# A change to a kernel

A Trainium2 kernel in raw Bass. Each change is traced through the code before it is run; then its result is given, and at the end why.

## The inputs

The reference program's inputs, by name, type and shape:

~~~text
L0_attn_hidden_states: float32 [8, 256, 256]
L0_attn_Wi: float32 [256, 256]
L0_attn_Wf: float32 [256, 256]
L0_attn_Wg: float32 [256, 256]
L0_attn_g_norm_weight: float32 [256]
L0_attn_Wo: float32 [256, 256]
L0_ffn_gate_w: float32 [8, 256]
L0_ffn_router_bias: float32 [8]
L0_ffn_W1: float32 [8, 256, 176]
L0_ffn_W3: float32 [8, 256, 176]
L0_ffn_W2: float32 [8, 176, 256]
L0_ffn_sw1: float32 [352, 256]
L0_ffn_sw3: float32 [352, 256]
L0_ffn_sw2: float32 [256, 352]
L1_attn_Wq: float32 [256, 256]
L1_attn_bq: float32 [256]
L1_attn_Wk: float32 [256, 256]
L1_attn_bk: float32 [256]
L1_attn_Wv: float32 [256, 256]
L1_attn_bv: float32 [256]
L1_attn_Wo: float32 [256, 256]
L1_attn_bo: float32 [256]
L1_ffn_gate_w: float32 [256, 16]
L1_ffn_expert_bias: float32 [16]
L1_ffn_shared_gate_w: float32 [256, 128]
L1_ffn_shared_up_w: float32 [256, 128]
L1_ffn_shared_down_w: float32 [128, 256]
L1_ffn_experts_gate_up: float32 [16, 256, 256]
L1_ffn_experts_down: float32 [16, 128, 256]
~~~

## The kernel

This version passes the check below. Parts that the changes do not touch are left out, as marked.

~~~python
import numpy as np
import concourse.bass as bass
from concourse import mybir
from contextlib import ExitStack
F32 = mybir.dt.float32
F16 = mybir.dt.float16
I32 = mybir.dt.int32
ALU = mybir.AluOpType
ACT = mybir.ActivationFunctionType
AX = mybir.AxisListType
P = 128
D = 256
KD = D // P
R = 8
B, S = 8, 256
BT = S // P
T = B * S
NTT = T // P
GT = 4
NG = NTT // GT
GW = GT * P
EPS = 1e-5
HEADS = 4
HD = D // HEADS
SCORE_SCALE = 0.5
BIG = 1.0e30
class Moe:
    def __init__(self, experts, hidden, shared):
        self.E, self.H, self.SH = experts, hidden, shared
        self.TILES = -(-(2 * T // P + experts - 1) // R) * R
        self.KH = [min(P, hidden - k) for k in range(0, hidden, P)]
        self.KS = [min(P, shared - k) for k in range(0, shared, P)]
MOE0 = Moe(8, 176, 352)
MOE1 = Moe(16, 128, 128)
MAXE = 16
def macaron_kernel(nc, a, out):
    ctx = ExitStack()
    with ctx:
        def sb(name, shape, dt=F32):
            return ctx.enter_context(nc.sbuf_tensor(name, shape, dt))
        def sem(name):
            return ctx.enter_context(nc.semaphore(name))
        X = sb("X", [P, NTT, D])
        XT = sb("XT", [P, KD, T])
        XN = sb("XN", [P, NTT, D])
        ident = sb("ident", [P, P])
        ones = sb("ones", [P, P])
        ones16 = sb("ones16", [P, P], F16)
        before16 = sb("before16", [P, P], F16)
        iota = sb("iota", [P, P])
        tokens16 = sb("tokens16", [P, NTT], F16)
        spare = sb("spare", [P, MOE1.TILES])
        epsc = sb("epsc", [P, 1])
        w13_at = sb("w13", [P, KD * MOE1.E * 2 * MOE1.H])
        w2_at = sb("w2", [P, MOE1.E * D])
        LAYERS = {}
        for n, m in (("f0", MOE0), ("f1", MOE1)):
            w2 = w2_at[:, :].rearrange("p (k e d) -> p k e d", k=len(m.KH), e=m.E)
            LAYERS[n] = dict(
                m=m,
                router=sb(n + "_router", [P, KD, m.E]),
                bias=sb(n + "_bias", [P, m.E]),
                w13=w13_at[:, 0:KD * m.E * 2 * m.H].rearrange("p (k e h) -> p k e h", k=KD, e=m.E),
                w2=[w2[0:kp, k] for k, kp in enumerate(m.KH)],
                s1=sb(n + "_s1", [P, KD, m.SH]),
                s3=sb(n + "_s3", [P, KD, m.SH]),
                s2=sb(n + "_s2", [P, len(m.KS), D]),
            )
        hw = {n: sb("h_" + n, [P, KD, D]) for n in ("wf", "wi", "wg", "wo")}
        hnorm = sb("h_norm", [P, KD])
        aw = {n: sb("a_" + n, [P, KD, D]) for n in ("wq", "wk", "wv", "wo")}
        abq = sb("a_bq", [P, KD])
        abk = sb("a_bk", [P, KD])
        abv = sb("a_bv", [P, D])
        abo = sb("a_bo", [P, D])
        st = sb("st", [P, NTT, 6])
        mv = sb("mv", [P, NTT, 2])
        sd = sb("sd", [P, NTT])
        rs = sb("rs", [P, NTT])
        zeros = sb("zeros", [P, D])
        wts = sb("wts", [P, 2, NTT])
        slots = sb("slots", [P, 2, NTT], I32)
        ARENA = 14400
        arena = sb("arena", [P, ARENA])
        class Carve:
            def __init__(self):
                self.at = 0
            def __call__(self, *shape, dt=F32, parts=P):
                size = 1
                for s in shape:
                    size *= s
                cols = -(-size * (2 if dt == F16 else 4) // 4)
                ap = arena[0:parts, self.at:self.at + cols]
                self.at += cols
                assert self.at <= ARENA, self.at
                if dt != F32:
                    ap = ap.bitcast(dt)
                if len(shape) == 1:
                    return ap
                names = "abcd"[:len(shape)]
                return ap.rearrange(f"p ({' '.join(names)}) -> p {' '.join(names)}",
                                    **{n: s for n, s in zip(names[1:], shape[1:])})
        c = Carve()
# ... lines 104 to 125 left out
        f_tok16 = [c(NTT, 48, dt=F16) for _ in range(2)]
        f_ge = c(48, MAXE, parts=1)
        marks_end, c.at = c.at, shared_at
        xs = [c(D) for _ in range(R)]
        xsT = [c(KD, P) for _ in range(2)]
        sg = [c(176) for _ in range(2)]
        hh = [c(176) for _ in range(2)]
        hT = [c(2, P) for _ in range(2)]
        ys = [c(D) for _ in range(R)]
# ... lines 135 to 139 left out
        f_rows = c(48, dt=I32)
        f_eidf = c(48, parts=1)
        f_eid = c(48, dt=I32, parts=1)
        f_sg = [c(GW) for _ in range(2)]
        f_HT = [c(3, GW) for _ in range(3)]
# ... lines 145 to 168 left out
        bank = [ctx.enter_context(nc.psum_tensor(f"bank{i}", [P, 512], F32)) for i in range(8)]
        x_rows = nc.dram_tensor("slot_rows", (MOE1.TILES * P, D), F32, kind="Internal").ap()
        y_rows = {n: nc.dram_tensor(n + "_result_rows", (2 * T + L["m"].TILES * P, D), F32, kind="Internal").ap()
                  for n, L in LAYERS.items()}
        x_in = [sem(f"x_in{g}") for g in range(NG)]
        loads = {}
        order = [("const", [(ident, a["ident"]), (ones, a["ones"]), (ones16, a["ones16"]),
                            (before16, a["before16"]), (iota, a["iota"]),
                            (tokens16, a["tokens16"]), (spare, a["spare"])])]
        for n in ("f0", "h", "f1", "a"):
            if n in LAYERS:
                L = LAYERS[n]
                order.append((n + "_router", [(L["router"], a[n + "_router"]), (L["bias"], a[n + "_bias"])]))
                order.append((n + "_shared", [(L["s1"], a[n + "_s1"]), (L["s3"], a[n + "_s3"]), (L["s2"], a[n + "_s2"])]))
                k0 = 0
                w2 = []
                for k, kp in enumerate(L["m"].KH):
                    w2.append((L["w2"][k], a[n + "_w2"][k0:k0 + kp]))
                    k0 += kp
                order.append((n + "_experts", [(L["w13"], a[n + "_w13"])] + w2))
            elif n == "h":
                order.append(("h", [(hw[k], a["h_" + k]) for k in hw] + [(hnorm, a["h_norm"])]))
            else:
                order.append(("a", [(aw[k], a["a_" + k]) for k in aw]
                              + [(abq, a["a_bq"]), (abk, a["a_bk"]), (abv, a["a_bv"]), (abo, a["a_bo"])]))
        for name, parts in order:
            loads[name] = (sem("in_" + name), 16 * len(parts))
        def load_now(eng, name):
            for dst, src in dict(order)[name]:
                full = dst[tuple(slice(None) for _ in dst.shape)]
                eng.dma_start(full, src).then_inc(loads[name][0], 16)
        def loaded(eng, name):
            eng.wait_ge(*loads[name])
        zero_q = sem("zero_q")
        eps_set = sem("eps_set")
        zeros_set = sem("zeros_set")
        rows_set = sem("rows_set")
        class Count:
            def __init__(self, of, start):
                self.sem, self.start = of, start
            def __call__(self, n):
                return self.sem, self.start + n
        made, left_at = {}, {}
        def count(name, total):
            if name not in made:
                made[name], left_at[name] = sem(name), 0
            got = Count(made[name], left_at[name])
            left_at[name] += total
            return got
        ROUTE_STEPS = 50
        def stage(number, kind, prev):
            totals = dict(stats=NTT, aggr=NG, stdev=NG, rstd=NG, xn=NTT, xT_psum=NTT, xT=NTT)
            mixes = kind in LAYERS
            lists = {}
            if mixes:
                m = LAYERS[kind]["m"]
                nk, tiles = len(m.KS), m.TILES
                totals |= dict(weighted1=NTT, combined1=NTT, slotted=1, rows_out=16 * 2 * NTT, rl_psum=NG, rl_copied=NG, lg_psum=NG, scored=1,
                               route=ROUTE_STEPS, both=1, pos_psum=1, marks=2, map_psum=1, rows=1, experts=1,
                               up=NG * nk, silu=NG * nk, hid=NG * nk, down=NTT, shared_added=NTT)
                totals |= {k: tiles for k in ("r_xT_psum", "r_xT", "r_up", "r_silu", "r_hid", "r_hT_psum",
                                              "r_hT", "r_down", "r_y")}
                lists = dict(row_in=(R, 16 * tiles // R), y_out=(R, 16 * tiles // R), y_in=(NG, 16 * (1 + KD)))
            elif kind == "h":
                totals |= {k: KD * NG for k in ("f_psum", "i_psum", "g_psum", "keep", "in_", "si", "sq", "t1",
                                                "t2", "scan", "gw", "so", "t3", "t")}
                totals |= dict(ms_psum=NG, ms=NG // 2, rms=NG // 2, o_psum=NTT)
            else:
                totals |= dict(q_psum=B, q=B * HEADS, k_psum=B, k=B * KD, xTb=B, v_psum=B, v=2 * B,
                               f_psum=B * HEADS, fT=B * KD, o_psum=B, bo=NG, exp=B * 2 * HEADS, pm=B * 2 * HEADS)
                totals |= {k: B * HEADS for k in ("s_psum", "mx", "nm", "ri", "pT_psum", "pT")}
            got = {k: count(k, n) for k, n in totals.items()}
            got |= {k: [count(f"{k}{q}", n) for q in range(copies)] for k, (copies, n) in lists.items()}
            got |= dict(kind=kind, prev=prev, mixes=mixes, before_attention=False, x_new=count(f"x_new{number % 2}", NTT))
            return got
        stages, prev = [], None
        for number, kind in enumerate(["f0", "h", "f0", "f1", "a", "f1"]):
            if prev is not None:
                prev["before_attention"] = kind == "a"
            prev = stage(number, kind, prev)
            stages.append(prev)
        out_stored = sem("out_stored")
        def known(j):
            return isinstance(j, int)
        def after(j, n):
            return not known(j) or j >= n
        def rounds(eng, tiles, body, more=0, ahead=None):
            ahead = ahead or (lambda j, n: None)
            ahead(0, 2 * R - 2)
            for j in range(2 * R - 2):
                body(j, j % R, j // R)
            with eng.Fori(1, tiles // R - 1) as i:
                ahead(R * i + R - 2, R)
                for u in range(R - 2, 2 * R - 2):
                    body(R * i + u, u % R, i + u // R)
            ahead(tiles - 2, 2)
            for j in range(tiles - 2, tiles + more):
                body(j, j % R, j // R)
        def sequences(eng, body):
            body(0, 0)
            body(1, 1)
            with eng.Fori(1, B // 2 - 1) as i:
                body(2 * i, 0)
                body(2 * i + 1, 1)
            body(B - 2, 0)
            body(B - 1, 1)
        def back(b, h, n):
            return (b, h - n) if h >= n else (b - 1, h - n + HEADS)
        block = ctx.enter_context(nc.Block())
        @block.sync
        def _(sp):
            x_dram = a["x"].rearrange("(g t p) d -> g p t d", g=NG, p=P)
            def load_x(g):
                sp.dma_start(X[:, g * GT:(g + 1) * GT, :], x_dram[g]).then_inc(x_in[g], 16)
            load_x(0)
            load_now(sp, "const")
            load_x(1)
            load_now(sp, "f0_router")
            load_x(2)
            load_x(3)
            load_now(sp, "f0_shared")
            for g in range(NG):
                sp.wait_ge(x_in[g], 16)
            sp.wait_ge(zeros_set, 1)
            sp.dma_start(x_rows.rearrange("(n p) d -> p n d", p=P),
                         zeros[:, :].unsqueeze(1).broadcast_to((P, MOE1.TILES, D))).then_inc(rows_set, 16)
            load_now(sp, "f0_experts")
            sp.wait_ge(*loads["f0_shared"])
            for name in ("h", "f1_router", "f1_shared", "a"):
                load_now(sp, name)
            for n, s in enumerate(stages):
                if not s["mixes"]:
                    continue
                tiles = LAYERS[s["kind"]]["m"].TILES
                sp.wait_ge(*s["rows_out"](16 * 2 * NTT))
                sp.wait_ge(*s["map_psum"](1))
                def load_rows(j, q, r):
                    if after(j, R):
                        sp.wait_ge(*s["r_xT_psum"](j - R + 1))
                    sp.dma_start(xs[q], x_rows[bass.ds(j * P, P), :]).then_inc(s["row_in"][q].sem, 16)
                rounds(sp, tiles, load_rows)
                for q in range(R):
                    sp.wait_ge(*s["y_out"][q](16 * tiles // R))
                sp.wait_ge(*s["up"](NG * len(LAYERS[s["kind"]]["m"].KS)))
                first = y_rows[s["kind"]][0:T, :].rearrange("(g t p) d -> g p t d", g=NG, p=P)
                second = y_rows[s["kind"]][T:2 * T, :].rearrange("(g t p) d -> g p t d", g=NG, p=P)
                for g in range(NG):
                    sp.dma_start(XN[:, g * GT:(g + 1) * GT, :], first[g]).then_inc(s["y_in"][g].sem, 16)
                    for k in range(KD):
                        sp.dma_start(XT[:, k, g * GW:(g + 1) * GW].rearrange("p (t d) -> p t d", t=GT),
                                     second[g][:, :, k * P:(k + 1) * P]).then_inc(s["y_in"][g].sem, 16)
                if s["kind"] == "f0" and stages[n + 1]["kind"] == "f1":
                    load_now(sp, "f1_experts")
            last = stages[-1]
            out_t = out.rearrange("(g t p) d -> g p t d", g=NG, p=P)
            for g in range(NG):
                sp.wait_ge(*last["x_new"](GT * (g + 1)))
                sp.dma_start(out_t[g], X[:, g * GT:(g + 1) * GT, :]).then_inc(out_stored, 16)
            sp.wait_ge(out_stored, 16 * NG)
        @block.gpsimd
        def _(pool):
            pool.memset(epsc[:, :], EPS).then_inc(eps_set, 1)
            pool.memset(zeros[:, :], 0.0).then_inc(zeros_set, 1)
            pool.wait_ge(rows_set, 16)
            def scatter(dst, idx, src, done):
                pool.indirect_dma_start(out=dst, out_offset=bass.IndirectOffsetOnAxis(ap=idx, axis=0),
                                        in_=src, in_offset=None).then_inc(done.sem, 16)
            def copy_sequence(s, b):
                pool.wait_ge(*s["xT"](BT * (b + 1)))
                if b >= 2:
                    pool.wait_ge(*s["v_psum"](b - 1))
                pool.tensor_copy(xTb[:, b % 2], XT[:, :, b * S:(b + 1) * S]).then_inc(s["xTb"].sem, 1)
            for n, s in enumerate(stages):
                if s["kind"] == "a":
                    for b in range(2, B):
                        copy_sequence(s, b)
                if not s["mixes"]:
                    continue
                tiles = LAYERS[s["kind"]]["m"].TILES
                pool.wait_ge(*s["slotted"](1))
                for i in range(NTT):
                    for k in range(2):
                        scatter(x_rows, slots[:, k, i:i + 1], XN[:, i, :], s["rows_out"])
                pool.wait_ge(*s["rows"](1))
                for j in range(tiles):
                    pool.wait_ge(*s["r_y"](j + 1))
                    scatter(y_rows[s["kind"]], f_rows[:, j:j + 1], ys[j % R], s["y_out"][j % R])
                pool.wait_ge(*s["shared_added"](NTT))
                for i in range(NTT):
                    if s["before_attention"] and i == 2 * GT:
                        for q in range(R):
                            pool.wait_ge(*s["y_out"][q](16 * tiles // R))
                        pool.memset(qz, 0.0).then_inc(zero_q, 1)
                        pool.memset(vz, 0.0).then_inc(zero_q, 1)
                    if s["before_attention"] and i == 3 * GT:
                        copy_sequence(stages[n + 1], 0)
                        copy_sequence(stages[n + 1], 1)
                    pool.wait_ge(*s["weighted1"](i + 1))
                    pool.tensor_tensor(X[:, i, :], XN[:, i, :], X[:, i, :], ALU.add).then_inc(s["combined1"].sem, 1)
        @block.scalar
        def _(act):
            act.wait_ge(eps_set, 1)
            def weight(s, g):
                if s is None or not s["mixes"]:
                    return
                act.wait_ge(*s["y_in"][g](16 * (1 + KD)))
                for i in range(GT * g, GT * (g + 1)):
                    act.activation(XN[:, i, :], XN[:, i, :], ACT.Copy,
                                   scale=wts[:, 0, i:i + 1]).then_inc(s["weighted1"].sem, 1)
            def stdev(s, g):
                act.wait_ge(*s["aggr"](g + 1))
                act.activation(sd[:, bass.ds(g * GT, GT)], mv[:, bass.ds(g * GT, GT), 1], ACT.Sqrt,
                               bias=epsc[:, :]).then_inc(s["stdev"].sem, 1)
            def copy_xT(s, g, t, banks=2):
                act.wait_ge(*s["xT_psum"](GT * g + t + 1))
                act.activation(XT[:, :, bass.ds((GT * g + t) * P, P)],
                               bank[t % banks][:, 0:D].rearrange("p (k n) -> p k n", k=KD),
                               ACT.Copy).then_inc(s["xT"].sem, 1)
            def mixture(s):
                L = LAYERS[s["kind"]]
                m = L["m"]
                nk = len(m.KS)
                def logits(g):
                    act.wait_ge(*s["rl_psum"](g + 1))
                    act.activation(lgT[0:m.E, :], bank[6][0:m.E, :], ACT.Copy).then_inc(s["rl_copied"].sem, 1)
                def shared_silu(first, end):
                    for n in range(first, end):
                        kp = m.KS[n % nk]
                        act.wait_ge(*s["up"](n + 1))
                        if n >= 2:
                            act.wait_ge(*s["hid"](n - 1))
                        act.activation(f_sg[n % 2][0:kp, :], bank[2 + n % 2][0:kp, :], ACT.Silu).then_inc(s["silu"].sem, 1)
                for g in range(NG):
                    weight(s["prev"], g)
                stdev(s, 0)
                stdev(s, 1)
                for g in range(NG):
                    for t in range(GT):
                        copy_xT(s, g, t)
                    if g + 2 < NG:
                        stdev(s, g + 2)
                    logits(g)
                act.wait_ge(*s["lg_psum"](NG))
                act.activation(f_score[:, 0:NTT * m.E], bank[7][:, 0:NTT * m.E], ACT.Sigmoid).then_inc(s["scored"].sem, 1)
                shared_silu(0, NG * nk)
                def xT(j, q, r):
                    act.wait_ge(*s["r_xT_psum"](j + 1))
                    if after(j, 2):
                        act.wait_ge(*s["r_up"](j - 1))
                    act.activation(xsT[q % 2], bank[q % 2][:, 0:D].rearrange("p (k n) -> p k n", k=KD),
                                   ACT.Copy).then_inc(s["r_xT"].sem, 1)
                def silu(j, q, r):
                    act.wait_ge(*s["r_up"](j + 1))
                    if after(j, 2):
                        act.wait_ge(*s["r_hid"](j - 1))
                    act.activation(sg[q % 2][:, 0:m.H], bank[2 + q % 2][:, 0:m.H], ACT.Silu).then_inc(s["r_silu"].sem, 1)
                def y(j, q, r):
                    act.wait_ge(*s["r_down"](j + 1))
                    if after(j, R):
                        act.wait_ge(*s["y_out"][q](16 * r))
                    act.activation(ys[q], bank[6 + q % 2][:, 0:D], ACT.Copy).then_inc(s["r_y"].sem, 1)
                def step(j, q, r):
                    if not known(j) or j < m.TILES:
                        silu(j, q, r)
                    if not known(j) or j + 2 < m.TILES:
                        xT(j + 2, (q + 2) % R, None)
                    if after(j, 2):
                        y(j - 2, (q - 2) % R, r if q >= 2 else r - 1)
                xT(0, 0, 0)
                xT(1, 1, 0)
                rounds(act, m.TILES, step, more=2)
            def recurrence(s):
                def first(g):
# ... lines 442 to 462 left out
                def mean_squares(half):
                    act.wait_ge(*s["ms_psum"](2 * half + 2))
                    act.activation(g_ms[:, 2 * GT * half:2 * GT * (half + 1)], bank[1][:, 2 * GT * half:2 * GT * (half + 1)],
                                   ACT.Sqrt, scale=1.0 / D, bias=epsc[:, :]).then_inc(s["ms"].sem, 1)
                def second(g):
                    for c in range(KD):
                        n = KD * g + c
                        act.wait_ge(*s["scan"](n + 1))
                        if g:
                            act.wait_ge(*s["t"](n - KD + 1))
                        act.activation(g_so[c], g_o[c], ACT.Sigmoid).then_inc(s["so"].sem, 1)
# ... lines 474 to 488 left out
                def copy_group(g):
                    for t in range(GT):
                        copy_xT(s, g, t, banks=1)
                def queries(b, side):
                    act.wait_ge(*s["q_psum"](b + 1))
                    for h in range(HEADS):
                        c, p = h // 2, h % 2
                        r = slice(p * HD, (p + 1) * HD)
                        act.activation(qz[r, side, h, :], bank[1][r, c * S:(c + 1) * S], ACT.Identity,
                                       bias=abq[r, c:c + 1]).then_inc(s["q"].sem, 1)
                def keys(b, side):
                    act.wait_ge(*s["k_psum"](b + 1))
                    for c in range(KD):
                        act.activation(kT[:, side, c, :], bank[1][:, c * S:(c + 1) * S], ACT.Identity,
                                       bias=abk[:, c:c + 1]).then_inc(s["k"].sem, 1)
                def exps(b, h):
                    n = HEADS * b + h
                    act.wait_ge(*s["nm"](n + 1))
                    if after(b, 1) or h >= 2:
                        act.wait_ge(*s["pT_psum"](n - 1))
                    for q in range(BT):
                        act.activation(pm[h % 2][:, q, :], bank[2 + h % 2][:, q * S:(q + 1) * S], ACT.Exp,
                                       scale=SCORE_SCALE, bias=nm[h % 2][:, q:q + 1],
                                       accum_out=sm[h % 2][:, q:q + 1]).then_inc(s["exp"].sem, 1)
                def copy_pT(b, h):
                    n = HEADS * b + h
                    act.wait_ge(*s["pT_psum"](n + 1))
                    if after(b, 1) or h >= 2:
                        act.wait_ge(*s["f_psum"](n - 1))
                    act.activation(pT[h % 2], bank[4 + h % 2][:, :].rearrange("p (k n) -> p k n", k=2),
                                   ACT.Copy).then_inc(s["pT"].sem, 1)
                def features(b, h, side):
                    act.wait_ge(*s["f_psum"](HEADS * b + h + 1))
                    act.activation(fT[:, side, h // 2, :], bank[6][:, (h // 2) * S:(h // 2 + 1) * S],
                                   ACT.Copy).then_inc(s["fT"].sem, 1)
# ... lines 524 to 564 left out
        def _(pe):
            loaded(pe, "const")
            def transpose_x(s, g, t, banks=2):
                i = GT * g + t
                pe.wait_ge(*s["xn"](i + 1))
                if i >= banks:
                    pe.wait_ge(*s["xT"](i - banks + 1))
                for k in range(KD):
                    last = pe.transpose(bank[t % banks][:, k * P:(k + 1) * P], XN[:, i, k * P:(k + 1) * P], ident[:, :])
                last.then_inc(s["xT_psum"].sem, 1)
            def mixture(s):
                L = LAYERS[s["kind"]]
                m = L["m"]
                E, nk = m.E, len(m.KS)
                def logits_back(g):
                    pe.wait_ge(*s["rl_copied"](g + 1))
                    for t in range(GT):
                        i = GT * g + t
                        last = pe.transpose(bank[7][:, i * E:(i + 1) * E], lgT[0:E, t * P:(t + 1) * P], ident[0:E, 0:E])
                    last.then_inc(s["lg_psum"].sem, 1)
                def logits(g):
                    pe.wait_ge(*s["xT"](GT * (g + 1)))
                    for k in range(KD):
                        last = pe.matmul(bank[6][0:E, :], L["router"][:, k, :], XT[:, k, g * GW:(g + 1) * GW],
                                         start=(k == 0), stop=(k == KD - 1))
                    last.then_inc(s["rl_psum"].sem, 1)
                def shared_up(first, end):
                    for n in range(first, end):
                        g, c = n // nk, n % nk
                        kp = m.KS[c]
                        if n >= 2:
                            pe.wait_ge(*s["hid"](n - 1))
                        for w, b in ((L["s1"], 2), (L["s3"], 4)):
                            for k in range(KD):
                                last = pe.matmul(bank[b + n % 2][0:kp, :], w[:, k, c * P:c * P + kp],
                                                 XT[:, k, g * GW:(g + 1) * GW], start=(k == 0), stop=(k == KD - 1))
                        last.then_inc(s["up"].sem, 1)
                def shared_down(g):
                    pe.wait_ge(*s["hid"](nk * (g + 1)))
                    for t in range(GT):
                        i = GT * g + t
                        if i >= 2:
                            pe.wait_ge(*s["shared_added"](i - 1))
                        for c, kp in enumerate(m.KS):
                            last = pe.matmul(bank[6 + i % 2][:, 0:D], f_HT[g % 3][0:kp, c, t * P:(t + 1) * P],
                                             L["s2"][0:kp, c, :], start=(c == 0), stop=(c == nk - 1))
                        last.then_inc(s["down"].sem, 1)
                def positions():
# ... lines 613 to 618 left out
                        last = pe.matmul(pos[:, (i + 1) * E:].rearrange("p (t e) -> p t e", e=E), ones16[:, :],
                                         marks[:, i * E:(i + 1) * E].unsqueeze(1).broadcast_to((P, n, E)),
                                         start=False, stop=(i == NTT - 1), skip_group_check=True)
                    last.then_inc(s["pos_psum"].sem, 1)
                def slot_tokens():
                    pe.wait_ge(*s["marks"](2))
                    for k in range(2):
                        for i in range(NTT):
                            last = pe.matmul(bank[1][:, k * m.TILES:(k + 1) * m.TILES], f_lo16[k][:, i, :],
                                             f_tok16[k][:, i, 0:m.TILES], start=(i == 0), stop=(i == NTT - 1))
                    last.then_inc(s["map_psum"].sem, 1)
                loaded(pe, s["kind"] + "_router")
                for g in range(NG):
                    for t in range(GT):
                        transpose_x(s, g, t)
                    if g:
                        logits_back(g - 1)
                    logits(g)
                logits_back(NG - 1)
                loaded(pe, s["kind"] + "_shared")
                shared_up(0, 2)
                positions()
                shared_up(2, 3 * nk)
                pe.wait_ge(*s["scored"](1))
                shared_down(0)
                slot_tokens()
                shared_up(3 * nk, 4 * nk)
                for g in range(1, NG):
                    shared_down(g)
                def xT(j, q, r):
                    pe.wait_ge(*s["row_in"][q](16 * (r + 1)))
                    if after(j, 2):
                        pe.wait_ge(*s["r_xT"](j - 1))
                    for k in range(KD):
                        last = pe.transpose(bank[q % 2][:, k * P:(k + 1) * P], xs[q][:, k * P:(k + 1) * P], ident[:, :])
                    last.then_inc(s["r_xT_psum"].sem, 1)
                held = {}
                def experts(j, n):
                    back = 2 if after(j, 2) else 0
                    _, held["e"] = nc.values_load_multi_w_load_instructions(
                        f_eid[0:1, bass.ds(j - back, n + back)], engines=(mybir.EngineType.PE,), min_val=0, max_val=E - 1,
                        skip_runtime_bounds_check_because="the vector engine has limited them to the experts")
                    held["first"] = j if known(j) else R - 2
                    held["back"] = back
                def expert(j, q, ago):
                    at = j - held["first"] if known(j) else (q + ago - held["first"]) % R - ago
                    return held["e"][at + held["back"]]
                def up(j, q, r):
                    e = expert(j, q, 0)
                    pe.wait_ge(*s["r_xT"](j + 1))
                    if after(j, 2):
                        pe.wait_ge(*s["r_hid"](j - 1))
                    for k in range(KD):
                        last = pe.matmul(bank[2 + q % 2][:, 0:2 * m.H], xsT[q % 2][:, k, :],
                                         L["w13"][:, k, bass.ds(e, 1), :], start=(k == 0), stop=(k == KD - 1))
                    last.then_inc(s["r_up"].sem, 1)
                def hid(j, q, r):
                    pe.wait_ge(*s["r_hid"](j + 1))
                    if after(j, 2):
                        pe.wait_ge(*s["r_hT"](j - 1))
                    for k, kp in enumerate(m.KH):
                        last = pe.transpose(bank[4 + q % 2][0:kp, k * P:(k + 1) * P],
                                            hh[q % 2][:, k * P:k * P + kp], ident[:, :])
                    last.then_inc(s["r_hT_psum"].sem, 1)
                def down(j, q, r):
                    e = expert(j, q, 2)
                    pe.wait_ge(*s["r_hT"](j + 1))
                    if after(j, 2):
                        pe.wait_ge(*s["r_y"](j - 1))
                    for k, kp in enumerate(m.KH):
                        last = pe.matmul(bank[6 + q % 2][:, 0:D], hT[q % 2][0:kp, k, :],
                                         L["w2"][k][:, bass.ds(e, 1), :], start=(k == 0), stop=(k == len(m.KH) - 1))
                    last.then_inc(s["r_down"].sem, 1)
                def step(j, q, r):
                    if not known(j) or j < m.TILES:
                        up(j, q, r)
                    if not known(j) or j + 2 < m.TILES:
                        xT(j + 2, (q + 2) % R, r if q < R - 2 else r + 1)
                    if after(j, 1) and (not known(j) or j - 1 < m.TILES):
                        hid(j - 1, (q - 1) % R, None)
                    if after(j, 2):
                        down(j - 2, (q - 2) % R, None)
                loaded(pe, s["kind"] + "_experts")
                pe.wait_ge(*s["experts"](1))
                xT(0, 0, 0)
                xT(1, 1, 0)
                rounds(pe, m.TILES, step, more=2, ahead=experts)
            def recurrence(s):
                loaded(pe, "h")
                def transpose_group(g):
                    for t in range(GT):
                        transpose_x(s, g, t, banks=1)
                def project(g):
                    pe.wait_ge(*s["xT"](GT * (g + 1)))
                    for c in range(KD):
                        n = KD * g + c
                        for k, (w, psum) in enumerate((("wf", s["f_psum"]), ("wi", s["i_psum"]), ("wg", s["g_psum"]))):
                            m = 3 * n + k
                            if m >= 4:
                                pe.wait_ge(*(s["in_"], s["t1"], s["gw"])[(m - 4) % 3]((m - 4) // 3 + 1))
                            for kk in range(KD):
                                last = pe.matmul(bank[2 + m % 4][:, :], hw[w][:, kk, c * P:(c + 1) * P],
                                                 XT[:, kk, g * GW:(g + 1) * GW], start=(kk == 0), stop=(kk == KD - 1))
                            last.then_inc(psum.sem, 1)
                            if g < 2 and k < 2:
                                transpose_x(s, g + 2, 2 * c + k, banks=1)
                        if c == 0 and g:
                            squares(g - 1)
                def squares(g):
                    if g == 2:
                        pe.wait_ge(*s["ms"](1))
                    pe.wait_ge(*s["sq"](KD * (g + 1)))
                    for t in range(GT):
                        for c in range(KD):
                            last = pe.matmul(bank[1][:, GT * g + t:GT * g + t + 1], g_sq[:, g % 2, c, t * P:(t + 1) * P], ones[:, 0:1],
                                             start=(c == 0), stop=(c == KD - 1))
                    last.then_inc(s["ms_psum"].sem, 1)
                def project_out(g):
                    pe.wait_ge(*s["t"](KD * (g + 1)))
                    for t in range(GT):
                        i = GT * g + t
                        if i >= 2:
                            pe.wait_ge(*s["x_new"](i - 1))
                        for c in range(KD):
                            last = pe.matmul(bank[6 + t % 2][:, 0:D], g_t[:, g % 2, c, t * P:(t + 1) * P], hw["wo"][:, c, :],
                                             start=(c == 0), stop=(c == KD - 1))
                        last.then_inc(s["o_psum"].sem, 1)
# ... lines 746 to 754 left out
            def attention(s):
                loaded(pe, "a")
                def transpose_group(g):
                    for t in range(GT):
                        transpose_x(s, g, t, banks=1)
                def project(b, w, psum):
                    for c in range(KD):
                        for k in range(KD):
                            last = pe.matmul(bank[1][:, c * S:(c + 1) * S], aw[w][:, k, c * P:(c + 1) * P],
                                             XT[:, k, bass.ds(b * S, S)], start=(k == 0), stop=(k == KD - 1))
                    last.then_inc(psum.sem, 1)
                def queries(b):
                    pe.wait_ge(*s["xT"](BT * (b + 1)))
                    if after(b, 1):
                        pe.wait_ge(*s["k"](KD * b))
                    project(b, "wq", s["q_psum"])
                def keys(b):
                    pe.wait_ge(*s["q"](HEADS * (b + 1)))
                    project(b, "wk", s["k_psum"])
                def values(b, side):
                    pe.wait_ge(*s["xTb"](b + 1))
                    if after(b, 3):
                        pe.wait_ge(*s["x_new"](BT * (b - 2)))
                    for t in range(BT):
                        for k in range(KD):
                            last = pe.matmul(bank[7][:, t * D:(t + 1) * D], xTb[:, side, k, t * P:(t + 1) * P],
                                             aw["wv"][:, k, :], start=(k == 0), stop=(k == KD - 1))
                    last.then_inc(s["v_psum"].sem, 1)
# ... lines 783 to 792 left out
                def transpose_weights(b, h):
                    n = HEADS * b + h
                    pe.wait_ge(*s["pm"](BT * (n + 1)))
                    if after(b, 1) or h >= 2:
                        pe.wait_ge(*s["pT"](n - 1))
                    for k in range(BT):
                        for q in range(BT):
                            last = pe.transpose(bank[4 + h % 2][:, k * S + q * P:k * S + (q + 1) * P],
                                                pm[h % 2][:, q, k * P:(k + 1) * P], ident[:, :])
                    last.then_inc(s["pT_psum"].sem, 1)
                def features(b, h, side):
# ... lines 804 to 814 left out
                def project_out(b, side):
                    pe.wait_ge(*s["fT"](KD * (b + 1)))
                    if not known(b) or b + 2 < B:
                        pe.wait_ge(*s["v"](2 * (b + 3)))
                    for t in range(BT):
                        for c in range(KD):
                            last = pe.matmul(bank[7][:, t * D:(t + 1) * D], fT[:, side, c, t * P:(t + 1) * P],
                                             aw["wo"][:, c, :], start=(c == 0), stop=(c == KD - 1))
                    last.then_inc(s["o_psum"].sem, 1)
                def step(b, side):
                    for h in range(HEADS):
                        here = not known(b) or b < B
                        ahead = not known(b) or b + 1 < B
                        if here:
                            scores(b, h, side)
                        if ahead and h == 0:
                            queries(b + 1)
                        if ahead and h == 1:
                            keys(b + 1)
                        if ahead and h == 2:
                            values(b + 1, 1 - side)
                        pb, ph = back(b, h, 2)
# ... lines 837 to 860 left out
        def _(dve):
            def x_tile(g, t):
                return X[:, bass.ds(GT * g + t, 1), :].rearrange("p a d -> p (a d)")
            def combine(s, g):
                dve.wait_ge(*s["y_in"][g](16 * (1 + KD)))
                for i in range(GT * g, GT * (g + 1)):
                    dve.wait_ge(*s["combined1"](i + 1))
                    x = X[:, i, :].rearrange("p (k d) -> p k d", k=KD)
                    dve.scalar_tensor_tensor(x, XT[:, :, i * P:(i + 1) * P], wts[:, 1, i:i + 1], x,
                                             ALU.mult, ALU.add).then_inc(s["x_new"].sem, 1)
# ... lines 871 to 883 left out
            def normalise(s, g):
                span = slice(GT * g, GT * (g + 1))
                dve.wait_ge(*s["stdev"](g + 1))
                dve.reciprocal(rs[:, span], sd[:, span]).then_inc(s["rstd"].sem, 1)
                dve.wait_ge(*s["rstd"](g + 1))
                for i in range(GT * g, GT * (g + 1)):
                    dve.tensor_scalar(XN[:, i, :], X[:, i, :], mv[:, i, 0:1], rs[:, i:i + 1],
                                      ALU.subtract, ALU.mult).then_inc(s["xn"].sem, 1)
            def norm(s, g):
                moments(s, g)
                normalise(s, g)
            def mixture(s):
                L = LAYERS[s["kind"]]
                m = L["m"]
                E, nk, NT = m.E, len(m.KS), m.TILES
                steps = [0]
                def chain(ins):
                    steps[0] += 1
                    ins.then_inc(s["route"].sem, 1)
                    dve.wait_ge(*s["route"](steps[0]))
                def by_expert(ap):
                    return ap[:, 0:NTT * E].rearrange("p (t e) -> p t e", e=E)
                score, sel, tmp, pos = (by_expert(x) for x in (f_score, f_sel, f_tmp, f_pos))
                oh = [by_expert(x) for x in f_oh]
                numbers = iota[:, 0:E]
                def over_experts(ap):
                    return ap.unsqueeze(2).broadcast_to((P, NTT, E))
                def choices():
                    dve.wait_ge(*s["scored"](1))
# ... lines 913 to 915 left out
                    for k in range(2):
# ... lines 917 to 919 left out
                        chain(dve.scalar_tensor_tensor(tmp, number, float(E), tmp, ALU.subtract, ALU.mult))
                        chain(dve.tensor_reduce(f_sum, tmp, AX.X, ALU.min))
                        chain(dve.tensor_scalar(f_sum, f_sum, float(E), None, ALU.add))
                        chain(dve.tensor_tensor(oh[k], number, over_experts(f_sum), ALU.is_equal))
# ... lines 924 to 958 left out
                def split_slots():
                    flat = "p a b -> p (a b)"
                    si = slots[:, :, :].rearrange(flat)
                    dve.wait_ge(*s["slotted"](1))
                    chain(dve.tensor_scalar(f_hi.rearrange(flat), si, 7, None, ALU.arith_shift_right))
                    chain(dve.tensor_scalar(f_lo.rearrange(flat), si, P - 1, None, ALU.bitwise_and))
                    chain(dve.tensor_copy(f_hif.rearrange(flat), f_hi.rearrange(flat)))
                    chain(dve.tensor_copy(f_lof.rearrange(flat), f_lo.rearrange(flat)))
                def mark(k):
                    chain(dve.tensor_tensor(f_hi16[k][:, :, 0:NT], iota[:, 0:NT].unsqueeze(1).broadcast_to((P, NTT, NT)),
                                            f_hif[:, k, :].unsqueeze(2).broadcast_to((P, NTT, NT)), ALU.is_equal))
                    chain(dve.tensor_tensor(f_tok16[k][:, :, 0:NT], f_hi16[k][:, :, 0:NT],
                                            tokens16[:, :].unsqueeze(2).broadcast_to((P, NTT, NT)), ALU.mult))
                    dve.tensor_tensor(f_lo16[k], iota[:, :].unsqueeze(1).broadcast_to((P, NTT, P)),
                                      f_lof[:, k, :].unsqueeze(2).broadcast_to((P, NTT, P)),
                                      ALU.is_equal).then_inc(s["marks"].sem, 1)
                def tile_experts():
                    ge = f_ge[:, 0:NT, 0:E]
                    chain(dve.tensor_tensor(ge, iota[0:1, 0:NT].unsqueeze(2).broadcast_to((1, NT, E)),
                                            f_cum[0:1, 0:E].unsqueeze(1).broadcast_to((1, NT, E)), ALU.is_ge))
                    chain(dve.tensor_reduce(f_eidf[:, 0:NT], ge, AX.X, ALU.add))
                    dve.tensor_scalar(f_eid[:, 0:NT], f_eidf[:, 0:NT], float(E - 1), None, ALU.min).then_inc(s["experts"].sem, 1)
                def rows():
                    dve.wait_ge(*s["map_psum"](1))
# ... lines 983 to 990 left out
                def shared_hidden(first, end):
                    for n in range(first, end):
                        g, c = n // nk, n % nk
                        kp = m.KS[c]
                        dve.wait_ge(*s["silu"](n + 1))
                        if g >= 3:
                            dve.wait_ge(*s["down"](GT * (g - 2)))
                        dve.tensor_tensor(f_HT[g % 3][0:kp, c, :], f_sg[n % 2][0:kp, :], bank[4 + n % 2][0:kp, :],
                                          ALU.mult).then_inc(s["hid"].sem, 1)
                def shared_add(g):
                    for t in range(GT):
                        i = GT * g + t
                        dve.wait_ge(*s["down"](i + 1))
                        dve.scalar_tensor_tensor(X[:, i, :], bank[6 + i % 2][:, 0:D], 0.5, X[:, i, :],
                                                 ALU.mult, ALU.add).then_inc(s["shared_added"].sem, 1)
# ... lines 1006 to 1029 left out
                dve.wait_ge(*s["shared_added"](NTT))
                assert steps[0] == ROUTE_STEPS, steps
                def hid(j, q, r):
                    dve.wait_ge(*s["r_silu"](j + 1))
                    if after(j, 2):
                        dve.wait_ge(*s["r_hT_psum"](j - 1))
                    dve.tensor_tensor(hh[q % 2][:, 0:m.H], sg[q % 2][:, 0:m.H], bank[2 + q % 2][:, m.H:2 * m.H],
                                      ALU.mult).then_inc(s["r_hid"].sem, 1)
                def hidT(j, q, r):
                    dve.wait_ge(*s["r_hT_psum"](j + 1))
                    if after(j, 2):
                        dve.wait_ge(*s["r_down"](j - 1))
                    for k, kp in enumerate(m.KH):
                        last = dve.tensor_copy(hT[q % 2][0:kp, k, :], bank[4 + q % 2][0:kp, k * P:(k + 1) * P])
                    last.then_inc(s["r_hT"].sem, 1)
                def step(j, q, r):
                    if after(j, 1):
                        hidT(j - 1, (q - 1) % R, None)
                    if not known(j) or j < NT:
                        hid(j, q, r)
                rounds(dve, NT, step, more=1)
            def recurrence(s):
                def front(g):
# ... lines 1053 to 1074 left out
                def scales(half):
                    span = slice(2 * GT * half, 2 * GT * (half + 1))
                    dve.wait_ge(*s["ms"](half + 1))
                    dve.reciprocal(g_rms[:, span], g_ms[:, span]).then_inc(s["rms"].sem, 1)
                    dve.wait_ge(*s["rms"](half + 1))
                def add_out(s, g):
                    for i in range(GT * g, GT * (g + 1)):
                        dve.wait_ge(*s["o_psum"](i + 1))
                        dve.scalar_tensor_tensor(X[:, i, :], bank[6 + i % 2][:, 0:D], g_rms[:, i:i + 1], X[:, i, :],
                                                 ALU.mult, ALU.add).then_inc(s["x_new"].sem, 1)
# ... lines 1085 to 1099 left out
            def attention(s):
                loaded(dve, "a")
                def rest(s, g):
                    normalise(s, g)
                    span = slice(GT * g, GT * (g + 1))
                    dve.wait_ge(*s["xn"](GT * (g + 1)))
                    dve.tensor_tensor(X[:, span, :], X[:, span, :], abo[:, :].unsqueeze(1).broadcast_to((P, GT, D)),
                                      ALU.add).then_inc(s["bo"].sem, 1)
# ... lines 1108 to 1117 left out
                def maxima(b, h):
                    n = HEADS * b + h
                    dve.wait_ge(*s["s_psum"](n + 1))
                    dve.tensor_reduce(mx[h % 2], bank[2 + h % 2][:, :].rearrange("p (q n) -> p q n", q=BT),
                                      AX.X, ALU.max).then_inc(s["mx"].sem, 1)
                    dve.wait_ge(*s["mx"](n + 1))
                    if after(b, 1) or h >= 2:
                        dve.wait_ge(*s["exp"](BT * (n - 1)))
                    dve.tensor_scalar(nm[h % 2], mx[h % 2], -SCORE_SCALE, None, ALU.mult).then_inc(s["nm"].sem, 1)
                def weights(b, h):
                    n = HEADS * b + h
                    dve.wait_ge(*s["exp"](BT * (n + 1)))
                    dve.reciprocal(ri[h % 2], sm[h % 2]).then_inc(s["ri"].sem, 1)
                    dve.wait_ge(*s["ri"](n + 1))
                    for q in range(BT):
                        dve.tensor_scalar(pm[h % 2][:, q, :], pm[h % 2][:, q, :], ri[h % 2][:, q:q + 1], None,
                                          ALU.mult).then_inc(s["pm"].sem, 1)
                def add_out(b):
                    dve.wait_ge(*s["o_psum"](b + 1))
                    dve.wait_ge(*s["bo"](NG))
                    for t in range(BT):
                        x = X[:, bass.ds(BT * b + t, 1), :].rearrange("p a d -> p (a d)")
                        dve.tensor_tensor(x, bank[7][:, t * D:(t + 1) * D], x, ALU.add).then_inc(s["x_new"].sem, 1)
                def step(b, side):
                    for h in range(HEADS):
# ... lines 1143 to 1151 left out
                        if known(b) and (b, h) == (0, 1):
                            rest(s, 3)
                    if after(b, 1):
                        add_out(b - 1)
                moments(s, 0)
                moments(s, 1)
                rest(s, 0)
                rest(s, 1)
                moments(s, 2)
                dve.wait_ge(zero_q, 2)
                values(0, 0)
                rest(s, 2)
                sequences(dve, step)
                step(B, 0)
# ... lines 1166 to 1174 left out
def constants():
    k = np.arange(P)
    return {
        "ident": np.eye(P, dtype=np.float32),
        "ones": np.ones((P, P), np.float32),
        "ones16": np.ones((P, P), np.float16),
        "before16": (k[:, None] < k[None, :]).astype(np.float16),
        "iota": np.broadcast_to(k.astype(np.float32), (P, P)).copy(),
        "tokens16": (1 + k[:, None] + P * np.arange(NTT)[None, :]).astype(np.float16),
        "spare": (2 * T + 1 + k[:, None] + P * np.arange(MOE1.TILES)[None, :]).astype(np.float32),
    }
def kernel(**inputs):
    import concourse.bacc as _bacc
    from concourse.bass_utils import run_bass_kernel_spmd as _run
    v = {k: np.asarray(x) for k, x in inputs.items()}
    def on_partitions(w):
        return np.ascontiguousarray(np.moveaxis(w.reshape(-1, P, *w.shape[1:]), 0, 1))
    def rows(w):
        n = -(-w.shape[0] // P)
        full = np.zeros((n * P, w.shape[1]), w.dtype)
        full[:w.shape[0]] = w
        return on_partitions(full)
    arrays = dict(constants())
    arrays["x"] = np.ascontiguousarray(v["L0_attn_hidden_states"].reshape(T, D))
    f0, f1, h, at = "L0_ffn_", "L1_ffn_", "L0_attn_", "L1_attn_"
# ... lines 1200 to 1223 left out
    args = {n: nc.dram_tensor("in_" + n, x.shape, mybir.dt.from_np(x.dtype), kind="ExternalInput").ap()
            for n, x in arrays.items()}
    out = nc.dram_tensor("out_x", (T, D), F32, kind="ExternalOutput").ap()
    macaron_kernel(nc, args, out)
    r = _run(nc, [{"in_" + n: x for n, x in arrays.items()}], core_ids=[0])
    return r.results[0]["out_x"].reshape(B, S, D)
~~~

## The check

Each version is built for the chip and then run in the instruction-level simulator with its race detector on. The run must end, and the outputs must be finite and agree with the reference within bounds. A version can fail by a data race, a semaphore race, a deadlock, NaN or inf, wrong values, a read of memory that it has not written, or a refusal by the build. The simulator fills memory that was never written with NaN and refuses most reads of bytes that still belong to an earlier tile.

## Change 1, to the kernel above

~~~diff
--- before.py
+++ after.py
@@ -24,11 +24,15 @@
 HD = D // HEADS
 SCORE_SCALE = 0.5
 BIG = 1.0e30
+def turns(tiles, q):
+    return len(range(q, tiles, R))
 class Moe:
     def __init__(self, experts, hidden, shared):
         self.E, self.H, self.SH = experts, hidden, shared
-        self.TILES = -(-(2 * T // P + experts - 1) // R) * R
-        self.KH = [min(P, hidden - k) for k in range(0, hidden, P)]
+        self.TILES = (2 * T + (P - 1) * experts) // P
+        parts = -(-hidden // P)
+        assert hidden % parts == 0
+        self.KH = [hidden // parts] * parts
         self.KS = [min(P, shared - k) for k in range(0, shared, P)]
 MOE0 = Moe(8, 176, 352)
 MOE1 = Moe(16, 128, 128)
@@ -228,7 +232,8 @@
                                up=NG * nk, silu=NG * nk, hid=NG * nk, down=NTT, shared_added=NTT)
                 totals |= {k: tiles for k in ("r_xT_psum", "r_xT", "r_up", "r_silu", "r_hid", "r_hT_psum",
                                               "r_hT", "r_down", "r_y")}
-                lists = dict(row_in=(R, 16 * tiles // R), y_out=(R, 16 * tiles // R), y_in=(NG, 16 * (1 + KD)))
+                lists = dict(row_in=[16 * turns(tiles, q) for q in range(R)], y_out=[16 * turns(tiles, q) for q in range(R)],
+                             y_in=[16 * (1 + KD)] * NG)
             elif kind == "h":
                 totals |= {k: KD * NG for k in ("f_psum", "i_psum", "g_psum", "keep", "in_", "si", "sq", "t1",
                                                 "t2", "scan", "gw", "so", "t3", "t")}
@@ -238,7 +243,7 @@
                                f_psum=B * HEADS, fT=B * KD, o_psum=B, bo=NG, exp=B * 2 * HEADS, pm=B * 2 * HEADS)
                 totals |= {k: B * HEADS for k in ("s_psum", "mx", "nm", "ri", "pT_psum", "pT")}
             got = {k: count(k, n) for k, n in totals.items()}
-            got |= {k: [count(f"{k}{q}", n) for q in range(copies)] for k, (copies, n) in lists.items()}
+            got |= {k: [count(f"{k}{q}", n) for q, n in enumerate(each)] for k, each in lists.items()}
             got |= dict(kind=kind, prev=prev, mixes=mixes, before_attention=False, x_new=count(f"x_new{number % 2}", NTT))
             return got
         stages, prev = [], None
@@ -254,15 +259,17 @@
             return not known(j) or j >= n
         def rounds(eng, tiles, body, more=0, ahead=None):
             ahead = ahead or (lambda j, n: None)
+            turned = (tiles - 2 * R + 2) // R
+            rest = 2 * R - 2 + turned * R
             ahead(0, 2 * R - 2)
             for j in range(2 * R - 2):
                 body(j, j % R, j // R)
-            with eng.Fori(1, tiles // R - 1) as i:
+            with eng.Fori(1, turned + 1) as i:
                 ahead(R * i + R - 2, R)
                 for u in range(R - 2, 2 * R - 2):
                     body(R * i + u, u % R, i + u // R)
-            ahead(tiles - 2, 2)
-            for j in range(tiles - 2, tiles + more):
+            ahead(rest, tiles - rest)
+            for j in range(rest, tiles + more):
                 body(j, j % R, j // R)
         def sequences(eng, body):
             body(0, 0)
@@ -308,7 +315,7 @@
                     sp.dma_start(xs[q], x_rows[bass.ds(j * P, P), :]).then_inc(s["row_in"][q].sem, 16)
                 rounds(sp, tiles, load_rows)
                 for q in range(R):
-                    sp.wait_ge(*s["y_out"][q](16 * tiles // R))
+                    sp.wait_ge(*s["y_out"][q](16 * turns(tiles, q)))
                 sp.wait_ge(*s["up"](NG * len(LAYERS[s["kind"]]["m"].KS)))
                 first = y_rows[s["kind"]][0:T, :].rearrange("(g t p) d -> g p t d", g=NG, p=P)
                 second = y_rows[s["kind"]][T:2 * T, :].rearrange("(g t p) d -> g p t d", g=NG, p=P)
@@ -357,7 +364,7 @@
                 for i in range(NTT):
                     if s["before_attention"] and i == 2 * GT:
                         for q in range(R):
-                            pool.wait_ge(*s["y_out"][q](16 * tiles // R))
+                            pool.wait_ge(*s["y_out"][q](16 * turns(tiles, q)))
                         pool.memset(qz, 0.0).then_inc(zero_q, 1)
                         pool.memset(vz, 0.0).then_inc(zero_q, 1)
                     if s["before_attention"] and i == 3 * GT:
@@ -678,7 +685,7 @@
                         pe.wait_ge(*s["r_hT"](j - 1))
                     for k, kp in enumerate(m.KH):
                         last = pe.transpose(bank[4 + q % 2][0:kp, k * P:(k + 1) * P],
-                                            hh[q % 2][:, k * P:k * P + kp], ident[:, :])
+                                            hh[q % 2][:, k * kp:(k + 1) * kp], ident[:, :])
                     last.then_inc(s["r_hT_psum"].sem, 1)
                 def down(j, q, r):
                     e = expert(j, q, 2)
~~~

### Trace

1. The hunks, in the diff's order.
   - Hunk 1 adds `turns(tiles, q)`, makes `TILES` `(2 * T + (P - 1) * experts) // P`, and makes `KH` equal parts. It touches the shapes of `spare`, `x_rows`, `y_rows`, the w2 views, `hT`, and every tile loop.
   - Hunks 2 and 3 give `row_in` and `y_out` per-slot totals, and `y_in` the same total in list form.
   - Hunk 4 rewrites the bounds of `rounds` with `turned` and `rest`.
   - Hunks 5 and 6 change the `y_out` waits of `sp` and `pool` to `16 * turns(tiles, q)`.
   - Hunk 7 changes the column slice of `hh` that PE transposes into banks 4 and 5.

2. New sizes. 2T = 4096. For MOE0, (4096 + 127*8) // 128 = 5112 // 128 = 39, where the old value was 40. For MOE1, (4096 + 127*16) // 128 = 6128 // 128 = 47, where it was 48. Is 39 enough tiles? The sum over experts of ceil(n_e/128) is at most (4096 + 127*8)/128 rounded down, so 39 holds the worst routing, and 47 does likewise for MOE1. Neither is a multiple of R = 8 any longer.

3. Buffers at the new sizes. `f_rows`, `f_eid`, `f_ge` and `f_tok16` are 48 wide and are sliced `0:NT`, so 39 and 47 fit. `spare` is built from `MOE1.TILES` on host and chip, 47 both times. The greatest spare row for f0, after the 1 that `spare` adds is taken off, is 4096 + 127 + 128*38 = 9087. `y_rows["f0"]` has 4096 + 39*128 = 9088 rows. The code that uses `spare` in `rows` is left out. `slot_tokens` writes bank 1 columns 0..77 or 0..93, within 512.

4. `KH`. For 176, `parts` = 2 and `KH` = [88, 88]; for 128 it is [128]. The w2 load takes rows `k0:k0+kp` = 0:88 and 88:176 into `w2[0:88, k]`. Does the `hh` slice agree? `hh[q % 2][:, k * kp:(k + 1) * kp]` gives 0:88 and 88:176, and the transpose output `bank[4 + q % 2][0:88, k*128:(k+1)*128]` is 88 partitions by 128. `hidT` copies the same 88 partitions, and `down` contracts `hT[0:88, k, :]` with `L["w2"][k]`, also 88. The hidden index matches on both sides, and all of them start at partition 0.

5. Semaphore totals. `turns(39, q)` is 5 for q = 0..6 and 4 for q = 7, which sums to 39. `turns(47, q)` is 6 for q = 0..6 and 5 for q = 7. `load_rows` adds 16 to `row_in[j % 8]` once per tile, and `scatter` adds 16 to `y_out[j % R]` once per tile. So the starts handed to later stages by `left_at[name] += total` agree, if each tile is issued once by each side.

6. `rounds` for tiles = 39: `turned` = (39 - 16 + 2) // 8 = 25 // 8 = 3, and `rest` = 14 + 24 = 38. The head runs j = 0..13. `Fori(1, 4)` has i = 1, 2, 3 with u = 6..13. Trip i = 1 gives j = 14..21, i = 2 gives 22..29, i = 3 gives 30..37. The tail runs from 38 to 38 + `more`. For 47: `turned` = 33 // 8 = 4, the loop covers 14..45, and the tail begins at 46. Each body is called once per j, so the coverage itself is right. The end of `Fori` is exclusive, since the old `Fori(1, 4)` at 40 tiles had its tail at 38.

7. `ahead` for PE: `ahead(38, 1)` calls `experts(38, 1)`, which loads `f_eid[36:39]`. `down` at j = 38 uses `expert(36, ...)`, with at = 36 - 38 = -2 and index 0. `up` at 38 uses index 2. The loop's last load is j = 30, covering 28..37. These indices close.

8. The bodies look ahead, however. PE `step` has `if not known(j) or j + 2 < m.TILES: xT(j + 2, (q + 2) % R, r if q < R - 2 else r + 1)`. Inside `Fori`, j is an expression on a register, so `known(j)` is false and the transpose is issued unconditionally. Does the largest loop j stay below TILES - 2? With 40 tiles it was 37, and 37 + 2 = 39 < 40. With 39 tiles the largest loop j is still 37, and 37 + 2 = 39, which is no tile.

9. That trip by hand: i = 3, u = 13, j = 37, q = 5, r = 3 + 1 = 4. The call is `xT(39, 7, 4)`. Its first line is `pe.wait_ge(*s["row_in"][q](16 * (r + 1)))`, so `row_in[7]` must reach start + 80, with start 0 in the first stage. `sp` loads q = 7 for j = 7, 15, 23, 31 only: 4 * 16 = 64. No j = 39 is loaded, because the tail of `rounds(sp, tiles, load_rows)` ends at 38.

10. Can a later increment raise `row_in[7]` from 64 to 80? The next ones are in the second f0 stage, issued by `sp`. Before that, `sp` runs `sp.wait_ge(*s["y_out"][q](16 * turns(tiles, q)))` for every q. In PE's order at j = 37, `xT(39)` stands before `hid(36)` and `down(35)`, so `r_down` stops at 35, for tiles 0..34. ACT's `y(35)` waits for `r_down(36)`, `pool` never scatters tile 35, and `y_out[3]` stops at 64 of the required 80. So `sp` waits for PE, and PE waits for `sp`.

11. ACT has the same look-ahead, `if not known(j) or j + 2 < m.TILES: xT(j + 2, ...)`. At j = 37 it calls `xT(39)`, which waits for `r_xT_psum` at 40 where only 39 tiles exist. That wait too cannot be met. DVE looks only backwards (`hidT(j - 1)`), so its loop alone would be sound. MOE1 repeats the fault: loop j = 45 calls `xT(47)` with 47 tiles.

12. Earlier failures? The first 14 tiles and the loop up to j = 36 use the same waits and two-deep buffers as at 40 tiles: `r_xT(j - 1)` guards banks 0 and 1, and `r_hid(j - 1)` guards banks 2 and 3. The shorter w2 loads still wait through `loads[name]`, whose total is `16 * len(parts)`, with three parts for f0. No read of unwritten bytes appears before the blocked wait, and the operands are legal partition-0 slices.

13. Weighing: the routing bound, the equal halves of the hidden width and the slot totals all hold. The certain fault on every schedule is PE's unconditional look-ahead to tile 39 in the last loop trip of the first f0 stage: it asks for 80 on a semaphore that stops at 64, while its only producer waits behind PE's own output. The forecast is a hang in the first mixture.

Verdict before the run: it deadlocks (chance of passing: 3 in 100).

### Result

The version deadlocked.

~~~text
DeadlockException: Deadlock detected!
simulate(): machine quiescent with 5 timeline(s) still parked — deadlock:
  Core 0: ACT waits for PE, PE waits for SP, SP waits for PL, PL waits for ACT.
  The program has branches, so an instruction said to be still to come may never run.
  Core 0: ACT is stuck at I-2257 (EventSemaphore, just before kernel.py:425): r_xT_psum (Sem144) is 39 and must be >= 40. PE I-4671 (Matmult, kernel.py:660) adds 1 on each pass of its loop, and PE is stuck in that loop at I-4969; 79 more instructions would add to it.
  Core 0: PE is stuck at I-4969 (EventSemaphore, just before kernel.py:660): row_in7 (Sem160) is 64 and must be >= 80. SP I-251 (DMACopy, kernel.py:315) would add 16, but comes 23 instructions after I-227, where SP is stuck; 5 more instructions would add to it.
  Core 0: SP is stuck at I-227 (EventSemaphore, just before kernel.py:323): y_out3 (Sem164) is 64 and must be >= 80. PL I-949 (DMACopy, kernel.py:341) would add 16, but comes 1 instruction after I-948, where PL is stuck; 17 more instructions would add to it.
  Core 0: PL is stuck at I-948 (RegisterMove, just before kernel.py:341): r_y (Sem152) is 35 and must be >= 36. ACT I-2176 (Activation, kernel.py:436) adds 1 on each pass of its loop, and ACT is stuck in that loop at I-2257; 79 more instructions would add to it.
  Core 0: DVE is stuck at I-9558 (EventSemaphore, just before kernel.py:1050): r_hT_psum (Sem149) is 36 and must be >= 37. PE I-4679 (Matmult, kernel.py:687) adds 1 on each pass of its loop, and PE is stuck in that loop at I-4969; 78 more instructions would add to it.
~~~

## Trying a fix

Steps 8 to 11 found it: PE's 64 of 80 on `row_in7` and ACT's 39 of 40 on `r_xT_psum` both come from `xT(39)`. One repair is to keep loop j below TILES - 2. The bound in `rounds` serves every engine and both layers at once.

~~~diff
--- before.py
+++ after.py
@@ -260,5 +260,5 @@
         def rounds(eng, tiles, body, more=0, ahead=None):
             ahead = ahead or (lambda j, n: None)
-            turned = (tiles - 2 * R + 2) // R
+            turned = (tiles - 2 * R) // R
             rest = 2 * R - 2 + turned * R
             ahead(0, 2 * R - 2)
~~~

At 39 tiles `turned` is 2 and `rest` 30; at 47 they are 3 and 38. The greatest loop j is 29 or 37, and the tail's known j drops the missing tile. `ahead` now loads 9 + 2 = 11 expert values in the tail, below the head's 14, and its indices end at 10. The remaining risk is a fault in the later stages or in the left-out lines, such as `rows` at odd tile counts, which the hang hid; it looks small. Chance of passing: 88 in 100.

The patched version passed the check.

The check passes, so the loop bound cures the fault and adds no wait. The patched version was not run on a chip. "The bound in `rounds` serves every engine" is false: `pool` scatters tiles in its own `for j in range(tiles)`; only SP, ACT, PE and DVE call `rounds`. The patch gives up one loop trip in each layer, so eight more tiles are unrolled. No other printed place needs mending.

## Why change 1 failed

Inside `Fori`, `known(j)` is false and a guard such as `j + 2 < m.TILES` is never tested, so the bounds in `rounds` alone must keep j + 2 a real tile. The old bounds ended the loop at `tiles` - 3. These are real semaphore waits in the code, and every instruction that could still meet one stands behind another wait of the ring, so a chip would hang too (not run).

The trace in hindsight. The trace's forecast was right. Steps 8 to 10 decided it, and step 11 found ACT's wait, which the message also prints. A detail of step 1 is false: it lists `hT` among the shapes that hunk 1 touches, but `hT = [c(2, P) for _ in range(2)]` does not change; only the rows of it in use do, now 0:88. Step 12's "shorter w2 loads" is wrong for one part: the old 128 and 48 rows became 88 and 88, so the second load grew. Nothing later rested on either. Step 11's MOE1 case was never reached in the failing run; the patched version removes it as well. The doubts closed in steps 2 to 5, that 39 and 47 tiles suffice, that the halves of 88 agree and that the slot totals match, are settled by the patched version for the inputs that the check simulated; for any other routing the tile counts rest on step 2's arithmetic. Step 3 left the spare-row use to left-out lines of `rows`.

To carry over. When a loop's trip bounds change, take the largest value of the register index and add every look-ahead in the bodies, since guards written as `not known(j) or j + 2 < m.TILES` do nothing inside the dynamic loop.
